# A change to a kernel

A Trainium2 kernel in raw Bass. Each change is traced through the code before it is run; then its result is given, and at the end why.

## The inputs

From the reference program:

~~~python
kernel_name = 'mk_xattn_ffn_d4_seqx_r4_756ab0'
~~~

The reference program's inputs, by name, type and shape:

~~~text
x: float32 [16, 256, 256]
ctx_2048: float32 [16, 256, 512]
itok_Bx1_68_817: int32 [16, 1]
mask_BxS2_if0: int32 [16, 256]
mask_BxS2_ik0: int32 [16, 256]
mask_BxS2_fk1: float32 [16, 256]
L0_xattn_b: float32 [256]
L0_ffn_router_w: float32 [256, 8]
L0_ffn_w1: float32 [8, 256, 1024]
L0_ffn_w2: float32 [8, 1024, 256]
L0_ffn_bias: float32 [1, 1, 256]
L1_xattn_W_in: float32 [256, 256]
L1_xattn_b_in: float32 [256]
L1_xattn_g_res: float32 [256]
L1_xattn_g_init: float32 [512]
L1_ffn_gate_w: float32 [8, 256]
L1_ffn_w_gate: float32 [8, 256, 352]
L1_ffn_w_up: float32 [8, 256, 352]
L1_ffn_w_down: float32 [8, 352, 256]
L1_ffn_sw_gate: float32 [256, 352]
L1_ffn_sw_up: float32 [256, 352]
L1_ffn_sw_down: float32 [352, 256]
L1_ffn_shared_gate_w: float32 [1, 256]
L2_xattn_b: float32 [1]
L2_ffn_n1_w: float32 [256]
L2_ffn_n2_w: float32 [256]
L2_ffn_wq: float32 [256, 256]
L2_ffn_wk: float32 [256, 256]
L2_ffn_wv: float32 [256, 256]
L2_ffn_wo: float32 [256, 256]
L2_ffn_qn_w: float32 [16]
L2_ffn_kn_w: float32 [16]
L2_ffn_gate_w: float32 [4, 256]
L2_ffn_e0_up: float32 [512, 256]
L2_ffn_e0_down: float32 [256, 512]
L2_ffn_e1_w1: float32 [512, 256]
L2_ffn_e1_w2: float32 [512, 256]
L2_ffn_e1_down: float32 [256, 512]
L2_ffn_e2_l1: float32 [512, 256]
L2_ffn_e2_l2: float32 [512, 512]
L2_ffn_e2_l3: float32 [512, 512]
L2_ffn_e2_l4: float32 [256, 512]
L2_ffn_e3_down: float32 [256, 256]
L2_ffn_e3_up: float32 [512, 256]
L2_ffn_e3_out: float32 [256, 512]
L3_xattn_W_src: float32 [512, 512]
L3_xattn_b_src: float32 [512]
L3_xattn_W_tgt: float32 [256, 256]
L3_xattn_b_tgt: float32 [256]
L3_xattn_W_out: float32 [256, 512]
L3_xattn_b_out: float32 [256]
L3_ffn_weight: float32 [256, 256]
L3_ffn_bias: float32 [256]
~~~

## The kernel

This version passes the check below. Parts that the changes do not touch are left out, as marked.

~~~python
from contextlib import ExitStack
import numpy as np
import concourse.bass as bass
from concourse import mybir
P = 128
F32 = mybir.dt.float32
BF16 = mybir.dt.bfloat16
I32 = mybir.dt.int32
U32 = mybir.dt.uint32
ALU = mybir.AluOpType
ACT = mybir.ActivationFunctionType
AX = mybir.AxisListType
F16 = mybir.dt.float16
B, S, D = 16, 256, 256
DC = 512
NT = B * S // P
TB = S // P
# ... lines 18 to 48 left out
    def sb(self, name, shape, dt=F32):
        return self.stack.enter_context(self.nc.sbuf_tensor(f"{self.name}_{name}", shape, dt))
    def ps(self, name, shape=(P, 512), dt=F32):
        return self.stack.enter_context(self.nc.psum_tensor(f"{self.name}_{name}", list(shape), dt))
    def sem(self, name):
        s = self.nc.alloc_semaphore(name=f"{self.name}_{name}")
        self.sems.append(s)
        return s
def bc(ap, n):
    return ap.unsqueeze(2).to_broadcast([ap.shape[0], ap.shape[1], n])
class Norm:
# ... lines 60 to 70 left out
    def place(self, st):
# ... lines 72 to 81 left out
        if self.by_act:
            self.rooted_in = [st.sem(f"n_rooted_in{i}") for i in range(2)]
            self.turn = st.sb("n_turn", [P, NT])
# ... lines 85 to 99 left out
    def rooted(self, eng, q, which=0):
        if self.given is None:
            eng.wait_ge(self.roots[which], q + 1)
        elif q == self.NQ - 1:
# ... lines 104 to 106 left out
    def gather(self, dve, t):
        dve.wait_ge(self.stats_done, t + 1)
        self.nc.vector.bn_aggr(self.mv[:, t, :], self.stats[:, t, :]).then_inc(self.mv_done, 1)
        if t % self.GQ == self.GQ - 1:
            dve.wait_ge(self.mv_done, t + 1)
            g = slice(t + 1 - self.GQ, t + 1)
            self.nc.vector.tensor_scalar(self.sq[:, g], self.mv[:, g, 1], LN_EPS, None, ALU.add
                                         ).then_inc(self.root_in[0], 1)
    def invert(self, dve, which, q):
        if self.by_act:
            nc, g = self.nc, slice(q * self.GQ, (q + 1) * self.GQ)
            a, r, w = (self.sq, self.sq2)[which][:, g], (self.rstd, self.rstd2)[which][:, g], self.turn[:, g]
# ... lines 119 to 124 left out
    def act_root(self, act, which, q):
        if self.by_act and q < self.NQ:
            g = slice(q * self.GQ, (q + 1) * self.GQ)
# ... lines 128 to 130 left out
    def statistics(self, dve, q):
# ... lines 132 to 138 left out
        g = slice(q * self.GQ, (q + 1) * self.GQ)
# ... lines 140 to 147 left out
    def second(self, dve, q):
        if self.double:
            nc, g = self.nc, slice(q * self.GQ, (q + 1) * self.GQ)
# ... lines 151 to 155 left out
    def apply(self, dve, q):
        nc, g = self.nc, slice(q * self.GQ, (q + 1) * self.GQ)
# ... lines 158 to 161 left out
        elif self.live is not None:
# ... lines 163 to 188 left out
    def on_vector(self, dve, before=lambda dve, q: None, after=lambda dve: None):
# ... lines 190 to 229 left out
    def root(self, pool, which, q):
        if which == 0 or self.double:
            g = slice(q * self.GQ, (q + 1) * self.GQ)
            if self.given is None:
                pool.wait_ge(self.root_in[which], q + 1)
            elif which == 1:
# ... lines 236 to 239 left out
    def on_pool(self, pool, before=lambda pool, q: None):
# ... lines 241 to 292 left out
    def hi_part(self, act, n):
        act.wait_ge(self.t_turned, n + 1)
        self.nc.scalar.activation(self.turned[0][:, :, n * S:(n + 1) * S],
                                  self.ps[n % 4][:, :, :, :].rearrange("p k u q -> p k (u q)"), ACT.Copy
# ... lines 297 to 334 left out
def attention_stage(nc, g, name, heads, kv, q_res, out_res, keys=None, causal=False, clears=(), moments=None):
    dh = D // heads
    rows = 1024 // heads
    per = P // rows
    aux = 3 * dh
    vw = 2 * dh
    G = P // vw
    HALF = heads // 2
    NH = 2 * B
# ... lines 344 to 351 stand in the diff
    query_from = [0, P] if causal else [0, 0]
    t_at = [0, S]
    used = sum(key_to)
    bias = None if keys is None else g.bias[keys]
    with Stage(nc, name) as st:
        kvb = st.sb("kv", [P, 2, TB, 2 * D])
# ... lines 358 to 364 stand in the diff
        oT = [st.sb(f"oT{i}", [P, 2, S]) for i in range(2)]
        pf = [st.sb(f"pf{i}", [P, TB * S]) for i in range(NPF)]
# ... lines 367 to 378 stand in the diff
            cut, mask_set = st.sem("cut"), st.sem("mask_set")
# ... lines 380 to 386 stand in the diff
        scoredT, probs, weighed = st.sem("scoredT"), st.sem("probs"), st.sem("weighed")
        summed, o_back, o_recip = st.sem("summed"), st.sem("o_back"), st.sem("o_recip")
        o_mul, o_done = st.sem("o_mul"), st.sem("o_done")
        if moments is not None:
            moments.place(st)
        if clears:
            per_step = [c.shape[0] // B // P for c in clears]
            zeros = st.sb("zeros", [P, max(per_step), 2 * D], F16)
            zeros_set = st.sem("zeros_set")
            cleared = [st.sem(f"cleared{i}") for i in range(len(clears))]
        n_consts = 3 + (1 if bias else 0)
        all_consts = n_consts + (2 if bias else 1)
        def slots():
            for j in range(-6, NH + 5):
                for i in range(HALF):
                    yield j, i, j * HALF + i
        def words(v):
            return v[:, :, :, :].rearrange("p t h r -> p (t h r)").bitcast(F32)
# ... lines 405 to 410 stand in the diff
                        if b >= 2:
                            sp.wait_ge(v_set, b - 1)
                        sp.dma_start(kvb[:, b % 2, :, :], kv[b, :, :].rearrange("(t p) d -> p t d", p=P)
                                     ).then_inc(kv_in[b % 2], 16)
# ... lines 415 to 419 left out
                            sp.dma_start(c[b * m * P:(b + 1) * m * P, :].rearrange("(p r) d -> p r d", p=P),
                                         zeros[:, 0:m, :]).then_inc(done, 16)
                    h = j - 1
                    if i == COPY_AT and 0 <= h < NH:
# ... lines 424 to 431 stand in the diff
            def _(pool):
                nc.gpsimd.memset(words(ks[0]), 0.0).then_inc(consts, 1)
                nc.gpsimd.tensor_copy(ident_h[:, :], g.ident[:, :]).then_inc(consts, 1)
                pool.wait_ge(consts, 1)
                nc.gpsimd.memset(ks[0][:, :, :, aux + 2:aux + 3], -1.0).then_inc(consts, 1)
                if bias:
                    pool.wait_ge(blank, 1)
                    nc.gpsimd.memset(qs[0][:, :, :, aux:aux + 2], 1.0).then_inc(consts, 1)
                def stack(b, part):
# ... lines 441 to 443 left out
                    sq, sk = qs[b % 2], ks[b % 2]
                    if part == 0:
                        pool.wait_ge(kv_in[b % 2], (b // 2 + 1) * 16)
                        if b == 0:
                            pool.wait_ge(consts, n_consts)
                        elif b == 1:
                            pool.wait_ge(blank, 3)
                            nc.gpsimd.memset(ks[1][:, :, :, aux + 2:aux + 3], -1.0).then_inc(consts, 1)
# ... lines 452 to 458 stand in the diff
                        nc.gpsimd.tensor_copy(sk[:, :, :, 0:dh], k).then_inc(k_hi, 1)
                        if bias:
                            for r in range(2):
                                nc.gpsimd.tensor_copy(
                                    sk[:, :, :, aux + r],
                                    bias[r][:, b * TB:(b + 1) * TB].unsqueeze(2).to_broadcast([P, TB, heads]))
                    elif part == 2:
# ... lines 466 to 468 left out
                    elif part == 3:
                        nc.gpsimd.tensor_copy(sk[:, :, :, 2 * dh:3 * dh], sk[:, :, :, 0:dh])
                    elif part == 4:
# ... lines 472 to 474 left out
                    elif part == 5:
                        nc.gpsimd.tensor_tensor(out=sk[:, :, :, dh:2 * dh], in0=k, in1=sk[:, :, :, 0:dh],
                                                op=ALU.subtract).then_inc(stacked, 1)
# ... lines 478 to 498 left out
                for j, i, n in slots():
                    b = (j + 4) // 2
                    if not causal and i == 0 and j % 2 == 0 and 0 <= b < B:
                        for part in range(7):
                            stack(b, part)
                    if causal and 0 <= n - LAG < N:
                        cut_late(n - LAG)
                    part = (j % 2 * HALF + i) // 2
                    if causal and i % 2 == 0 and part < 7 and 0 <= b < B:
                        stack(b, part)
                        if b == 0 and part == 6:
                            make_mask()
                    if i == HALF - 1 and out_res is None and 0 <= j - 4 < NH:
# ... lines 512 to 516 left out
            @block.tensor
            def _(pe):
                pe.wait_ge(consts, n_consts)
                def score(n, u):
                    h = n // HALF
# ... lines 522 to 533 stand in the diff
                def scoreT(n, u):
                    h = n // HALF
                    j, r0 = n % HALF // per, n % per * rows
                    if u == 0:
                        if n % HALF == 0:
                            pe.wait_ge(nm_in[h % 2], (h // 2 + 1) * 16 * per)
                        if n >= 2:
# ... lines 541 to 547 stand in the diff
                    h, b = w // 2, w // 4
                    if c == 0:
                        pe.wait_ge(cut if causal else probs, (w + 1) * G)
                        if w % 4 == 0:
                            pe.wait_ge(v_set, b + 1)
                        if w % 2 == 0 and h >= 2:
                            pe.wait_ge(o_mul, h - 1)
                    for lane in range(G):
                        n = w * G + lane
                        m = pe.matmul(O_ps[h % 2][lane * vw:(lane + 1) * vw, w % 2, query_from[c]:S],
                                      va[b % VR][:, c, n % heads, :],
                                      pf[n % NPF][:, t_at[c]:t_at[c] + S - query_from[c]],
# ... lines 560 to 593 stand in the diff
                    for s in range(2):
                        for u in range(TB):
                            m = pe.transpose(B_ps[h % 2][:, s * TB + u, :], oT[h % 2][:, s, u * P:u * P + P],
                                             g.ident[:, :])
                    m.then_inc(o_back, 1)
                for j, i, n in slots():
                    for u in range(TB):
                        if 0 <= n < N:
                            score(n, u)
                        if 0 <= n - LAG < N:
                            scoreT(n - LAG, u)
                    for c in range(TB):
                        w = n - LAG - G - 1 - c * APART
                        if w % G == 0 and 0 <= w < N:
                            weigh(w // G, c)
                    if i == BACK_AT and 0 <= j - 4 < NH:
# ... lines 610 to 625 stand in the diff
                    if h >= 2:
                        act.wait_ge(o_back, h - 1)
                    nc.scalar.activation(oT[h % 2][:, :, :], O_ps[h % 2][:, :, :], ACT.Copy).then_inc(summed, 1)
                def exps(n):
                    act.wait_ge(scoredT, n + 1)
                    if n >= NPF:
# ... lines 632 to 639 stand in the diff
                        exps(n - LAG)
            @block.vector
            def _(dve):
                nc.vector.memset(words(qs[0]), 0.0).then_inc(blank, 1)
                dve.wait_ge(blank, 1)
                first = q_res[:, 0:TB, :].rearrange("p t (h d) -> p t h d", d=dh)
                nc.vector.tensor_copy(qs[0][:, :, :, 0:dh], first).then_inc(q_first, 1)
                nc.vector.memset(words(ks[1]), 0.0).then_inc(blank, 1)
                dve.wait_ge(q_first, 1)
                nc.vector.tensor_copy(qs[0][:, :, :, dh:2 * dh], qs[0][:, :, :, 0:dh])
                nc.vector.tensor_tensor(qs[0][:, :, :, 2 * dh:3 * dh], first, qs[0][:, :, :, 0:dh], ALU.subtract
                                        ).then_inc(q_first, 1)
                nc.vector.memset(words(qs[1]), 0.0).then_inc(blank, 1)
                for v in va:
# ... lines 654 to 672 stand in the diff
                        if n >= 2:
                            dve.wait_ge(maxed, n - 1)
                        for u in range(TB):
                            m = nc.vector.tensor_tensor_reduce(
                                masked[n % 2][u][:, 0:key_to[u]], ps[:, s_at[u]:s_at[u] + key_to[u]],
                                mq[:, S - key_to[u]:S], 1.0, -3.0e38, ALU.add, ALU.max, mx[h % 2][:, u, i:i + 1])
                    else:
                        m = nc.vector.tensor_reduce(mx[h % 2][:, :, i], ps[:, :].rearrange("p (u k) -> p u k", u=TB),
                                                    AX.X, ALU.max)
                    m.then_inc(maxed, 1)
                def copy_max(h):
# ... lines 684 to 690 stand in the diff
                    sums = B_ps[h % 2].rearrange("p s (g e) -> p s g e", e=vw)
                    dve.wait_ge(o_back, h + 1)
                    if h:
                        dve.wait_ge(o_mul, h)
# ... lines 695 to 708 left out
                def stat_at(j):
                    b = (j - 6) // 2
                    if heads == 8:
                        return {2: (b, 0), 3: (b, 1)} if j % 2 == 0 else {}
                    if j == NH + 4:
# ... lines 714 to 721 stand in the diff
                        divide(j - 4)
                    if 0 <= n < N:
                        maxima(n)
                    if i == DIV_AT and heads == 16 and 0 <= j - 4 < NH:
# ... lines 726 to 817 left out
def turn_stage(nc, g, name, src, hi, lo, fetch=()):
    with Stage(nc, name) as st:
        ps = [st.ps(f"ps{i}", [P, KD, TB, P]) for i in range(4)]
        turned, hi_done, lo_done = st.sem("turned"), st.sem("hi_done"), st.sem("lo_done")
        fetched = st.sem("fetched")
        with nc.Block() as block:
# ... lines 824 to 839 left out
            def _(act):
                for n in range(NT // TB):
                    act.wait_ge(turned, n + 1)
                    nc.scalar.activation(hi[:, :, n * S:(n + 1) * S],
                                         ps[n % 4][:, :, :, :].rearrange("p k u q -> p k (u q)"), ACT.Copy
# ... lines 845 to 852 left out
def route_stage(nc, g, name, hi, lo, w, experts, c, kind, shared=False, to=None):
    E = experts
    n_cols = E + (1 if shared else 0)
    with Stage(nc, name) as st:
        wh, wl = st.sb("wh", [P, KD, n_cols], F16), st.sb("wl", [P, KD, n_cols], F16)
# ... lines 858 to 875 left out
        consts, step = st.sem("consts"), st.sem("step")
        w_split, logits, exp_in, exps = st.sem("w_split"), st.sem("logits"), st.sem("exp_in"), st.sem("exps")
        oh_done, ranks = st.sem("oh_done"), st.sem("ranks")
        with nc.Block() as block:
            @block.gpsimd
            def _(pool):
                nc.gpsimd.iota(order_i[:, :], pattern=[[-1, E]], base=E, channel_multiplier=0).then_inc(consts, 1)
                nc.gpsimd.memset(ones_b[:, :], 1.0).then_inc(consts, 1)
                nc.gpsimd.memset(zero[:, :], 1.0).then_inc(consts, 1)
                nc.gpsimd.iota(block_i[:, :], pattern=[[1, BLOCKS]], base=0, channel_multiplier=0
                               ).then_inc(consts, 1)
                nc.gpsimd.iota(lane_i[:, :], pattern=[[1, 1]], base=0, channel_multiplier=1).then_inc(consts, 1)
                pool.wait_ge(consts, 5)
                nc.gpsimd.affine_select(out=before_b[:, :], in_=ones_b[:, :], compare_op=ALU.is_gt, fill=0.0,
                                        base=0, pattern=[[1, P]], channel_multiplier=-1).then_inc(consts, 1)
                nc.gpsimd.tensor_copy(order[:, :], order_i[:, :]).then_inc(consts, 1)
                nc.gpsimd.tensor_copy(block_no[:, :], block_i[:, :]).then_inc(consts, 1)
                nc.gpsimd.tensor_copy(lane[:, :], lane_i[:, :]).then_inc(consts, 1)
            @block.tensor
            def _(pe):
# ... lines 896 to 904 left out
                if to is not None:
                    pe.wait_ge(consts, 9)
# ... lines 907 to 918 left out
            def _(dve):
# ... lines 920 to 941 left out
                dve.wait_ge(consts, 9)
# ... lines 943 to 1029 left out
class Layer:
    def __init__(self, fin, fout, func, gated=False):
        self.kt = [(k, min(P, fin - k)) for k in range(0, fin, P)]
        self.chunks = [(f, min(P, fout - f)) for f in range(0, fout, P)]
        self.fin, self.fout, self.func, self.gated = fin, fout, func, gated
class Expert:
    def __init__(self, hidden, fout_from, loads):
# ... lines 1037 to 1044 left out
        self.n_chunks = 2 * sum(len(l.chunks) for l in hidden)
        self.n_units = 2 * (len(hidden) + 1)
class Unit:
    def __init__(self, n, i, l, a, at, ready, free):
        self.n, self.i, self.l, self.a = n, i, l, a
        self.at, self.ready, self.free = at, ready, free
class Piece:
    def __init__(self, mat, slot, n, src, dst, cols, rows):
        self.mat, self.slot, self.n = mat, slot, n
        self.src, self.dst, self.cols, self.rows = src, dst, cols, rows
def experts_stage(nc, g, name, hi, lo, c, experts, rows_out=None, packed=None, send=None, bias=None, moments=None, pack=None, pour=None, raw=None):
# ... lines 1056 to 1065 left out
    RING = 4 if packed is None else 6
# ... lines 1067 to 1074 left out
    for first in range(0, NE, 1 if packed is None else 2):
        ex = experts[first]
        for i in range(NPAIR):
            split_to = {}
            for l in range(len(ex.hidden) + 1):
                for a in range(2):
# ... lines 1081 to 1085 left out
                    if l < len(ex.hidden):
                        lay = ex.hidden[l]
                        plan.append(Unit(n, i, l, a, chunk, ready, reads_of.get(key)))
                        for _ in lay.chunks:
                            wide = 2 if lay.gated and packed is None else 1
                            if bank + wide > 4:
                                bank = 0
                            used = list(range(bank, bank + wide))
                            bank = (bank + wide) % 4
# ... lines 1095 to 1110 left out
    for n, ex in enumerate(experts):
        at = 0
        for rows_, width in ex.mats if packed is None else ():
            full, rest = rows_ // P * width, rows_ % P
            slot = at_stage % NSTG
            for p in range(0, full, CUT):
                pieces.append(Piece(at_stage, slot, n, p, at + p, min(CUT, full - p), P))
            if rest:
                pieces.append(Piece(at_stage, slot, n, full, at + full, width, rest))
# ... lines 1120 to 1122 left out
            at += full + (width if rest else 0)
# ... lines 1124 to 1126 left out
    of_expert = [[k for k, p in enumerate(pieces) if p.n == n] for n in range(NE)] + [[]]
    with Stage(nc, name) as st:
        w_all = [st.sb(f"w{i}", [P, 2 * v], F16) for i, v in enumerate(cols)]
# ... lines 1130 to 1135 left out
        hh = [[st.sb(f"hh{a}{i}", [P, FT, gn], F16) for i in range(n_hbuf)] for a in range(2)]
        hl = [[st.sb(f"hl{a}{i}", [P, FT, gn], F16) for i in range(n_hbuf)] for a in range(2)]
# ... lines 1138 to 1141 left out
        if not by_pe:
            Y = [st.ps(f"Y{i}") for i in range(gt)]
            xT = [st.sb(f"xT{i}", [P, 2, KD, gn], F16) for i in range(RING if by_dma else 0)]
        else:
            pairs = [st.ps(f"Y{i}") for i in range(2)]
            Y = [pairs[u % 2][:, u // 2 * D:(u // 2 + 1) * D] for u in range(gt)]
            T = [st.ps(f"T{i}", [P, 2, KD, 2, P], F16) for i in range(2)]
            rb = [st.sb(f"rb{i}", [P, gt, 2 * D], F16) for i in range(RING)]
            xT = [st.sb(f"xT{i}", [P, 2, KD, gn], F16) for i in range(2)]
            ident_h = st.sb("ident_h", [P, P], F16)
# ... lines 1152 to 1170 left out
        for un in plan:
            ex = experts[un.n]
            if un.l < len(ex.hidden):
                for _ in ex.hidden[un.l].chunks:
# ... lines 1175 to 1190 left out
        with nc.Block() as block:
            @block.sync
            def _(sp):
                def load(n):
                    ex = experts[n]
                    for m, (a, b) in enumerate(ex.mats):
# ... lines 1197 to 1208 left out
                def store(n):
                    for a in range(2) if packed is None else (n % 2,):
                        at = n * tiles + (a * gt if packed is None else 0)
                        sp.wait_ge(added, at + gt)
                        sp.dma_start(rows_out[at * P:(at + gt) * P, :].rearrange("(t p) d -> p t d", p=P),
# ... lines 1214 to 1228 left out
                for n in range(NE):
# ... lines 1230 to 1233 left out
                    elif n == 0:
# ... lines 1235 to 1256 left out
            def _(pool):
                if by_pe:
                    nc.gpsimd.tensor_copy(ident_h[:, :], g.ident[:, :]).then_inc(ident_set, 1)
# ... lines 1260 to 1286 left out
            def _(pe):
                def turn(b):
                    if not by_pe or b >= BLKS:
                        return
                    pe.wait_ge(rows_in[b % RING], (b // RING + 1) * 16)
                    for j in range(HALVES):
                        h = b * HALVES + j
                        if h >= 2:
                            pe.wait_ge(copied, h - 1)
                        for r in range(2):
                            for k in range(KD):
                                for u in range(2):
                                    m = pe.transpose(T[h % 2][:, r, k, u, :],
                                                     rb[b % RING][:, 2 * j + u, r * D + k * P:r * D + (k + 1) * P],
                                                     ident_h[:, :])
                        m.then_inc(turned, 1)
                if by_pe:
                    pe.wait_ge(ident_set, 1)
                turn(0)
                turn(1)
                for un in plan:
                    ex, par, a = experts[un.n], un.n % NW, un.a
                    lay, m0 = layer_of(un), first_of_layer(ex, un.l)
                    if un.i == 0 and (a == 0 or packed is not None):
# ... lines 1311 to 1313 left out
                        elif un.l == 0:
# ... lines 1315 to 1317 left out
                    if un.l < len(ex.hidden):
# ... lines 1319 to 1325 left out
                        for f, (f0, fn) in enumerate(lay.chunks):
                            q = un.at + f
# ... lines 1328 to 1332 left out
                            for v, bank in enumerate(pair_of(q, lay)):
                                at, wd = place(ex, m0 + v), ex.mats[m0 + v][1]
                                k_all, done = 3 * len(lay.kt), 0
                                for W, x_hi in ((wh, True), (wh, False), (wl, True)):
                                    for k, (k0, kn) in enumerate(lay.kt):
                                        if un.l:
                                            X = (hh if x_hi else hl)[a][(un.l - 1) % n_hbuf][0:kn, k, :]
                                        elif raw is not None:
# ... lines 1341 to 1343 left out
                                        mm = pe.matmul(bank[0:fn, :],
                                                       W[par][0:kn, at + k * wd + f0:at + k * wd + f0 + fn], X,
# ... lines 1346 to 1348 left out
                    else:
                        at, wd = place(ex, m0), ex.mats[-1][1]
                        for u in range(gt):
                            t = un.at + u
# ... lines 1353 to 1355 left out
                            for W, x_hi in ((wh, True), (wh, False), (wl, True)):
                                for k, (k0, kn) in enumerate(lay.kt):
                                    X = (hh if x_hi else hl)[a][(un.l - 1) % n_hbuf]
                                    mm = pe.matmul(Y[u][:, 0:wd], X[0:kn, k, u * P:u * P + P],
                                                   W[par][0:kn, at + k * wd:at + (k + 1) * wd],
# ... lines 1361 to 1363 left out
                    turn(next_block(un))
            @block.scalar
            def _(act):
                def convert(k):
# ... lines 1368 to 1371 left out
                    nc.scalar.activation(wh[p.n % 2][0:p.rows, p.dst:p.dst + p.cols],
                                         wf[p.slot][0:p.rows, p.src:p.src + p.cols], ACT.Copy, scale=WS
                                         ).then_inc(w_hi, 1)
                def copy(b):
                    if not by_pe or b >= BLKS:
                        return
                    for j in range(HALVES):
                        h = b * HALVES + j
                        act.wait_ge(turned, h + 1)
                        nc.scalar.activation(xT[b % 2][:, :, :, j * 2 * P:(j + 1) * 2 * P],
                                             T[h % 2][:, :, :, :, :].rearrange("p r k u q -> p r k (u q)"), ACT.Copy
# ... lines 1383 to 1407 left out
            def _(dve):
# ... lines 1409 to 1419 left out
                for un in plan:
# ... lines 1421 to 1438 left out
                    for u in range(gt):
# ... lines 1440 to 1445 left out
                        else:
                            row = t - un.n * tiles
                            if pour is not None and un.n == 0:
                                dve.wait_ge(poured, row + 1)
# ... lines 1450 to 1511 left out
def linear_stage(nc, g, name, parts, cols, post, held, gained=False, begin=None, prepare=None, finish=None, moments=None):
    wf, gain_sb, vec = held
    KT = sum(w for _, _, w in parts)
    with Stage(nc, name) as st:
        wh, wl = st.sb("wh", [P, KT, cols], F16), st.sb("wl", [P, KT, cols], F16)
        ps = [st.ps(f"ps{i}") for i in range(4)]
# ... lines 1518 to 1521 left out
        with nc.Block() as block:
            @block.scalar
            def _(act):
                if gained:
                    act.wait_ge(w_scaled, KT)
                nc.scalar.activation(wh[:, :, :], wf[:, :, :], ACT.Copy, scale=WS).then_inc(w_hi, 1)
# ... lines 1528 to 1539 left out
            def _(pe):
                pe.wait_ge(w_lo, 1)
                for t in range(NT):
                    if t >= 4:
                        pe.wait_ge(posted, t - 3)
                    q, total, at = 0, 3 * KT, 0
# ... lines 1546 to 1577 left out
def ready(st, mats, gain=None, vector=None, cols=None):
    rows = sum(m.shape[0] for m in mats)
    a, b = cols or (0, mats[0].shape[1])
    wf = st.sb("ready_w", [P, rows // P, b - a])
    fetch, at = [], 0
# ... lines 1583 to 1598 left out
class Depool:
    RING, GROUP = 8, 2
    def __init__(self, g, ctx, lens, gain, bias, out):
        self.g, self.ctx, self.lens_in, self.gain_src, self.bias_src, self.out = g, ctx, lens, gain, bias, out
    def place(self, st):
# ... lines 1604 to 1606 left out
        self.row_i, self.row = st.sb("p_row_i", [P, S], I32), st.sb("p_row", [P, S])
# ... lines 1608 to 1627 left out
        self.loaded, self.consts, self.step0 = st.sem("p_loaded"), st.sem("p_consts"), st.sem("p_step0")
# ... lines 1629 to 1655 left out
    def begin_pool(self, pool):
        nc = self.g.nc
        nc.gpsimd.iota(self.row_i[:, :], pattern=[[1, S]], base=0, channel_multiplier=0).then_inc(self.consts, 1)
        nc.gpsimd.iota(self.pos_i[:, :], pattern=[[P, TB]], base=0, channel_multiplier=1).then_inc(self.consts, 1)
        nc.gpsimd.memset(self.eye2[:, :, :], 0.0).then_inc(self.consts, 1)
        pool.wait_ge(self.consts, 3)
        nc.gpsimd.affine_select(out=self.eye2[:, :, :], in_=self.eye2[:, :, :], compare_op=ALU.not_equal, fill=1.0,
                                base=0, pattern=[[P, TB], [-1, S]], channel_multiplier=1).then_inc(self.consts, 1)
# ... lines 1664 to 1733 left out
    def begin_vector(self, dve):
# ... lines 1735 to 1753 left out
        dve.wait_ge(self.consts, 4)
        nc.vector.tensor_copy(self.row[:, :], self.row_i[:, :]).then_inc(self.step0, 1)
# ... lines 1756 to 1803 left out
def qkv_stage(nc, g, name, hi, lo, wf, q_gain, k_gain, q, k_rows, kv, xin):
    HEADS, dh, QT, QN, AHEAD = 16, D // 16, 4, NT // 4, 3
    scale = dh ** -0.5
    with Stage(nc, name) as st:
# ... lines 1808 to 1822 left out
        with nc.Block() as block:
            @block.sync
            def _(sp):
# ... lines 1826 to 1828 left out
                rows = kv.rearrange("b (u p) n -> (b u) p n", p=P)
# ... lines 1830 to 1834 left out
                for t in range(NT):
                    sp.wait_ge(v_left, t + 1)
                    sp.dma_start(rows[t, :, D:2 * D], vb[t % 4][:, :]).then_inc(v_kept[t % 4], 16)
# ... lines 1838 to 1863 left out
            def _(act):
                nc.scalar.activation(wh[:, :, :], wf[:, :, :], ACT.Copy, scale=WS).then_inc(w_hi, 1)
# ... lines 1866 to 1947 left out
def fp8_stage(nc, g, io, xn, out):
    GQ = 8
    with Stage(nc, "fp8") as st:
        wf, wq = st.sb("wf", [P, KD, D]), st.sb("wq", [P, KD, D], BF16)
        bias = st.sb("bias", [P, D])
        mx, amax, am = (st.sb(n, [P, 2]) for n in ("mx", "amax", "am"))
        scl, inv, left, part, am_hi, am_lo, s_hi, s_lo = (st.sb(n, [P, 2]) for n in (
# ... lines 1955 to 1964 left out
        loaded, maxed, all_max, ident_set = st.sem("loaded"), st.sem("maxed"), st.sem("all_max"), st.sem("ident_set")
# ... lines 1966 to 1968 left out
        pick, rows = st.sb("pick", [P, P], BF16), st.sb("rows", [P, D], BF16)
# ... lines 1970 to 1972 left out
        with nc.Block() as block:
# ... lines 1974 to 1984 left out
            def _(pool):
                nc.gpsimd.tensor_copy(ident_b[:, :], g.ident[:, :]).then_inc(ident_set, 1)
                nc.gpsimd.memset(pick[:, :], 0.0).then_inc(row_set, 1)
                nc.gpsimd.memset(rows[:, :], 0.0).then_inc(row_set, 1)
# ... lines 1989 to 1992 left out
                pool.wait_ge(maxed, 2)
# ... lines 1994 to 1996 left out
            def _(dve):
# ... lines 1998 to 2002 left out
                nc.vector.tensor_reduce(mx[:, 0:1], xn[:, :, :].rearrange("p t d -> p (t d)"), AX.X, ALU.max,
                                        apply_absolute_value=True).then_inc(maxed, 1)
                dve.wait_ge(loaded, 32)
                nc.vector.tensor_reduce(mx[:, 1:2], wf[:, :, :].rearrange("p t d -> p (t d)"), AX.X, ALU.max,
                                        apply_absolute_value=True).then_inc(maxed, 1)
# ... lines 2008 to 2033 left out
                for r in range(3):
                    at = slice(32 * r, 32 * r + 1)
# ... lines 2036 to 2081 left out
            def _(act):
# ... lines 2083 to 2090 left out
                for t in range(NT):
# ... lines 2092 to 2096 left out
                    nc.scalar.activation(xqT[t % 2][:, :, :], T[t % 2][:, :, :], ACT.Copy).then_inc(copied, 1)
# ... lines 2098 to 2107 left out
        self.xn, self.to, self.rows = xn, to, rows
# ... lines 2109 to 2205 left out
class Project:
    RING = 4
    def __init__(self, ctx, w, bias, out, mask):
        self.ctx, self.w, self.bias, self.out, self.mask = ctx, w, bias, out, mask
    def place(self, st, g):
        KC, N = DC // P, 2 * D
# ... lines 2212 to 2249 left out
    def on_tensor(self, pe):
        KC, N = DC // P, 2 * D
        def turn(t):
            if t % TB == 0:
                pe.wait_ge(self.ctx_in[t // TB % 3], (t // TB // 3 + 1) * 16)
            if t >= 2:
                pe.wait_ge(self.hi_done, t - 1)
                pe.wait_ge(self.lo_done, t - 1)
            for k in range(KC):
                m = pe.transpose(self.T[t % 2][:, k, :], self.cb[t // TB % 3][:, t % TB, k * P:k * P + P],
                                 self.g.ident[:, :])
            m.then_inc(self.turned, 1)
# ... lines 2262 to 2278 left out
    def on_scalar(self, act):
        nc = self.g.nc
        act.wait_ge(self.w_in, 16)
        nc.scalar.activation(self.wh[:, :, :], self.wf[:, :, :], ACT.Copy, scale=WS).then_inc(self.w_hi, 1)
        act.wait_ge(self.b_in, 32)
        nc.scalar.activation(self.bh[:, :], self.bf[:, :], ACT.Copy, scale=WS).then_inc(self.w_hi, 1)
# ... lines 2285 to 2318 left out
def combine_stage(nc, g, name, to, rows, norm, project=None, fetch=()):
# ... lines 2320 to 2399 left out
class Pack:
# ... lines 2401 to 2424 left out
        for (a, b), at, load in zip(self.mats, self.places, self.loads):
# ... lines 2426 to 2431 left out
    def store(self, sp, e):
        sp.wait_ge(self.w_lo, e + 1)
        at = (self.first + e) * P
        sp.dma_start(self.packed[at:at + P, :], self.wp[e % 2][:, :]).then_inc(self.stored[e % 2], 16)
# ... lines 2436 to 2462 left out
def router_columns(st, router, shared=None):
# ... lines 2464 to 2469 left out
def capacity_layer(nc, g, io, deps):
    n_rows, rows = g.rows0.shape[0], g.rows0
# ... lines 2472 to 2488 left out
def gated_layer(nc, g, io):
    n_rows, rows = g.rows1.shape[0], g.rows1
# ... lines 2491 to 2509 left out
def self_layer(nc, g, io):
    MASKED = 64
    kv = nc.dram_tensor("self_kv", (B, S, 2 * D), F32).ap()
# ... lines 2513 to 2585 left out
def build(nc, io, out):
    g = Shared()
    with Stage(nc, "all") as st:
# ... lines 2589 to 2596 left out
        g.rows0 = nc.dram_tensor("rows0", (2 * E0 * CAP, 2 * D), F16).ap()
        g.rows1 = nc.dram_tensor("rows1", (BLOCKS * BT, 2 * D), F16).ap()
        g.packed = nc.dram_tensor("packed", (E1 * P, 2 * sum(-(-a // P) * b for a, b in GATED_MATS)), F16).ap()
# ... lines 2600 to 2669 left out
~~~

## The check

Each version is built for the chip and then run in the instruction-level simulator with its race detector on. The run must end, and the outputs must be finite and agree with the reference within bounds. A version can fail by a data race, a semaphore race, a deadlock, NaN or inf, wrong values, a read of memory that it has not written, or a refusal by the build. The simulator fills memory that was never written with NaN and refuses most reads of bytes that still belong to an earlier tile.

## Change 1, to the kernel above

~~~diff
--- before.py
+++ after.py
@@ -344,8 +344,13 @@
     N = B * heads
     LAG = heads + 1
     RING, VR, NPF = 6, 5, 3 * G
-    BACK_AT, MAX_AT, TURN_Q_AT, TURN_K_AT = (1, 2, 5, 7) if heads == 16 else (1, 1, 3, 3)
-    COPY_AT, DIV_AT, KEYS_AT, SUM_AT = (3, 2, 1, 5) if heads == 16 else (2, 3, 1, 3)
+    wide = heads == 16
+    SB = 3 if wide else 2
+    BACK_AT, MAX_AT, TURN_Q_AT, TURN_K_AT = (1, 2, 4, (5, 7)) if wide else (1, 1, 3, (3,))
+    COPY_AT, DIV_AT, KEYS_AT, SUM_AT = (3, 2, ((2, 6), (1, 1)), 5) if wide else (2, 3, ((1, 1),), 3)
+    PARTS = len(TURN_K_AT)
+    QP = 1 if wide else 2
+    CP = 4 // PARTS
     APART = G // 2 if heads == 16 else 0
     key_to = [P, S] if causal else [S, S]
     s_at = [0, key_to[0]]
@@ -358,7 +363,7 @@
         qs = [st.sb(f"qs{i}", [P, TB, heads, rows], F16) for i in range(2)]
         ks = [st.sb(f"ks{i}", [P, TB, heads, rows], F16) for i in range(2)]
         va = [st.sb(f"va{r}", [P, TB, heads, vw]) for r in range(VR)]
-        qT = [st.sb(f"qT{i}", [P, 4, S], F16) for i in range(RING)]
+        qT = [st.sb(f"qT{i}", [P, 8, S], F16) for i in range(RING // 2)]
         kT = [st.sb(f"kT{i}", [P, 4, S], F16) for i in range(RING)]
         mx = [st.sb(f"mx{i}", [P, TB, HALF], F16) for i in range(2)]
         nmT = [st.sb(f"nmT{i}", [HALF, S], F16) for i in range(2)]
@@ -367,12 +372,12 @@
         rs = st.sb("rs", [P, 2 * TB, G])
         on = [st.sb(f"on{i}", [P, 2, TB, P // 2]) for i in range(2)]
         ident_h = st.sb("ident_h", [P, P], F16)
-        S_ps = [st.ps(f"S{i}") for i in range(2)]
+        S_ps = [st.ps(f"S{i}") for i in range(SB)]
         ST_ps = [st.ps(f"ST{i}") for i in range(2)]
         O_ps = [st.ps(f"O{i}", [P, 2, S]) for i in range(2)]
         B_ps = [o[:, :, :].rearrange("p s (u q) -> p (s u) q", u=TB) for o in O_ps]
-        MH_ps = [st.ps(f"M{i}", [P, 8, P], F16) for i in range(2)]
-        N_ps = MH_ps[0]
+        K_ps = st.ps("K", [P, 6 if wide else 8, P], F16)
+        N_ps = K_ps[0:HALF, 4:6, :] if wide else st.ps("N", [HALF, TB, P], F16)[:, :, :]
         if causal:
             mq = st.sb("mq", [P, S])
             masked = [[st.sb(f"masked{i}{u}", [P, S]) for u in range(TB)] for i in range(2)]
@@ -380,7 +385,8 @@
         kv_in = [st.sem(f"kv_in{i}") for i in range(2)]
         consts, v_ones, blank, q_first = st.sem("consts"), st.sem("v_ones"), st.sem("blank"), st.sem("q_first")
         k_hi, v_set, stacked = st.sem("k_hi"), st.sem("v_set"), st.sem("stacked")
-        chunks, q_turned, k_turned = st.sem("chunks"), st.sem("q_turned"), st.sem("k_turned")
+        chunks, k_turned = st.sem("chunks"), st.sem("k_turned")
+        q_in = [st.sem(f"q_in{i}") for i in range(2)]
         scored, maxed = st.sem("scored"), st.sem("maxed")
         nm_turned, nm_rows = st.sem("nm_turned"), st.sem("nm_rows")
         nm_in = [st.sem(f"nm_in{i}") for i in range(2)]
@@ -405,6 +411,25 @@
         with nc.Block() as block:
             @block.sync
             def _(sp):
+                def turn_queries(b, a):
+                    if a == 0:
+                        sp.wait_ge(stacked, b + 1)
+                    if a == 0 and b == 0:
+                        sp.wait_ge(q_first, 2)
+                        sp.wait_ge(consts, n_consts)
+                    elif a == 0 and b == 1:
+                        sp.wait_ge(consts, all_consts)
+                    elif a == 0:
+                        sp.wait_ge(q_in[b % 2], b // 2 * 32 * QP)
+                    else:
+                        sp.wait_ge(q_in[b % 2], b // 2 * 32 * QP + 32)
+                    if a == 0 and b >= RING // 2:
+                        sp.wait_ge(scoredT, (b - RING // 2 + 1) * heads)
+                    v = qs[b % 2][:, :, :, :].rearrange("p t h r -> p t (h r)")
+                    c = slice(a * 8 // QP, (a + 1) * 8 // QP)
+                    for u in range(TB):
+                        sp.dma_start_transpose(qT[b % (RING // 2)][:, c, u * P:u * P + P],
+                                               v[:, u, c.start * P:c.stop * P]).then_inc(q_in[b % 2], 16)
                 for j, i, n in slots():
                     b = (j + 6) // 2
                     if i == 0 and j % 2 == 0 and 0 <= b < B:
@@ -424,8 +449,11 @@
                         sp.wait_ge(nm_rows, h + 1)
                         for a in range(per):
                             row = a * rows + aux + 2
-                            sp.dma_start(qT[h % RING][row:row + 1, 0:HALF // per, :], nmT[h % 2][a:HALF:per, :]
-                                         ).then_inc(nm_in[h % 2], 16)
+                            c0 = h % 2 * 4
+                            sp.dma_start(qT[h // 2 % (RING // 2)][row:row + 1, c0:c0 + HALF // per, :],
+                                         nmT[h % 2][a:HALF:per, :]).then_inc(nm_in[h % 2], 16)
+                    if i == TURN_Q_AT and 0 <= j + 2 < NH and j % 2 < QP:
+                        turn_queries((j + 2) // 2, j % 2)
                 for i in range(len(clears)):
                     sp.wait_ge(cleared[i], 16 * B)
             @block.gpsimd
@@ -452,7 +480,8 @@
                             if bias:
                                 nc.gpsimd.memset(qs[1][:, :, :, aux:aux + 2], 1.0).then_inc(consts, 1)
                         else:
-                            pool.wait_ge(chunks, 4 * (b - 1))
+                            pool.wait_ge(chunks, 2 * PARTS * (b - 1))
+                            pool.wait_ge(q_in[b % 2], b // 2 * 32 * QP)
                         if b:
                             nc.gpsimd.tensor_copy(sq[:, :, :, 0:dh], q).then_inc(k_hi, 1)
                     elif part == 1:
@@ -522,12 +551,13 @@
                     j, r0 = n % HALF // per, n % per * rows
                     if u == 0:
                         if n % HALF == 0:
-                            pe.wait_ge(q_turned, h + 1)
-                            pe.wait_ge(k_turned, h + 1)
-                        if n >= 2:
-                            pe.wait_ge(maxed, n - 1)
-                    m = pe.matmul(S_ps[n % 2][:, s_at[u]:s_at[u] + key_to[u]],
-                                  qT[h % RING][r0:r0 + rows, j, u * P:u * P + P],
+                            b = h // 2
+                            pe.wait_ge(q_in[b % 2], b // 2 * 32 * QP + 32 * min(h % 2 + 1, QP))
+                            pe.wait_ge(k_turned, (h + 1) * PARTS)
+                        if n >= SB:
+                            pe.wait_ge(maxed, n - SB + 1)
+                    m = pe.matmul(S_ps[n % SB][:, s_at[u]:s_at[u] + key_to[u]],
+                                  qT[h // 2 % (RING // 2)][r0:r0 + rows, h % 2 * 4 + j, u * P:u * P + P],
                                   kT[h % RING][r0:r0 + rows, j, 0:key_to[u]], start=True, stop=True)
                     if u == TB - 1:
                         m.then_inc(scored, 1)
@@ -541,7 +571,7 @@
                             pe.wait_ge(probs, n - 1)
                     m = pe.matmul(ST_ps[n % 2][:, t_at[u]:t_at[u] + S - query_from[u]],
                                   kT[h % RING][r0:r0 + rows, j, u * P:u * P + P],
-                                  qT[h % RING][r0:r0 + rows, j, query_from[u]:S], start=True, stop=True)
+                                  qT[h // 2 % (RING // 2)][r0:r0 + rows, h % 2 * 4 + j, query_from[u]:S], start=True, stop=True)
                     if u == TB - 1:
                         m.then_inc(scoredT, 1)
                 def weigh(w, c):
@@ -560,34 +590,29 @@
                                       start=(c == 0), stop=(c == TB - 1))
                     if c == TB - 1:
                         m.then_inc(weighed, 1)
-                def turn(h, i):
-                    v = (qs, ks)[i][h // 2 % 2][:, :, :, :].rearrange("p t h r -> p t (h r)")
-                    for c in range(4):
-                        for u in range(TB):
-                            j = h % 2 * 4 + c
-                            m = pe.transpose(MH_ps[i][:, c * TB + u, :], v[:, u, j * P:j * P + P], ident_h[:, :])
-                    m.then_inc(chunks, 1)
-                def turn_queries(h):
+                def turn_keys(h, part):
                     b = h // 2
                     pe.wait_ge(stacked, b + 1)
-                    if b == 0:
-                        pe.wait_ge(q_first, 2)
-                    elif b == 1:
+                    if b == 1:
                         pe.wait_ge(consts, all_consts)
-                    if h >= 3:
+                    if h or part:
+                        pe.wait_ge(k_turned, h * PARTS + part)
+                    if wide and h >= 3:
                         pe.wait_ge(nm_rows, h - 2)
-                    if h:
-                        pe.wait_ge(q_turned, h)
-                    turn(h, 0)
-                def turn_keys(h):
-                    if h:
-                        pe.wait_ge(k_turned, h)
-                    turn(h, 1)
+                    v = ks[b % 2][:, :, :, :].rearrange("p t h r -> p t (h r)")
+                    for c in range(CP):
+                        for u in range(TB):
+                            j = h % 2 * 4 + part * CP + c
+                            m = pe.transpose(K_ps[:, c * TB + u, :], v[:, u, j * P:j * P + P], ident_h[:, :])
+                    m.then_inc(chunks, 1)
                 def turn_max(h):
                     pe.wait_ge(maxed, (h + 1) * HALF)
-                    pe.wait_ge(q_turned, min(h + 3, NH))
+                    if h:
+                        pe.wait_ge(nm_rows, h)
+                    if wide:
+                        pe.wait_ge(k_turned, min(h + 3, NH) * PARTS)
                     for u in range(TB):
-                        m = pe.transpose(N_ps[0:HALF, u, :], mx[h % 2][:, u, :], ident_h[:, :])
+                        m = pe.transpose(N_ps[:, u, :], mx[h % 2][:, u, :], ident_h[:, :])
                     m.then_inc(nm_turned, 1)
                 def turn_back(h):
                     pe.wait_ge(summed, h + 1)
@@ -610,16 +635,16 @@
                         turn_back(j - 4)
                     if i == MAX_AT and 0 <= j - 1 < NH:
                         turn_max(j - 1)
-                    if i == TURN_Q_AT and 0 <= j + 2 < NH:
-                        turn_queries(j + 2)
-                    if i == TURN_K_AT and 0 <= j + 2 < NH:
-                        turn_keys(j + 2)
+                    if i in TURN_K_AT and 0 <= j + 2 < NH:
+                        turn_keys(j + 2, TURN_K_AT.index(i))
             @block.scalar
             def _(act):
-                def copy_keys(h):
-                    act.wait_ge(chunks, 2 * h + 2)
-                    nc.scalar.activation(kT[h % RING][:, :, :],
-                                         MH_ps[1][:, :, :].rearrange("p (c u) q -> p c (u q)", c=4), ACT.Copy
+                def copy_keys(h, part):
+                    act.wait_ge(chunks, h * PARTS + part + 1)
+                    if h >= RING and part == 0:
+                        act.wait_ge(scoredT, (h - RING + 1) * HALF)
+                    nc.scalar.activation(kT[h % RING][:, part * CP:(part + 1) * CP, :],
+                                         K_ps[:, 0:CP * TB, :].rearrange("p (c u) q -> p c (u q)", c=CP), ACT.Copy
                                          ).then_inc(k_turned, 1)
                 def copy_sums(h):
                     act.wait_ge(weighed, 2 * h + 2)
@@ -632,8 +657,9 @@
                         act.wait_ge(weighed, (n - NPF) // G + 1)
                     nc.scalar.activation(pf[n % NPF][:, 0:used], ST_ps[n % 2][:, 0:used], ACT.Exp).then_inc(probs, 1)
                 for j, i, n in slots():
-                    if i == KEYS_AT and 0 <= j + 1 < NH:
-                        copy_keys(j + 1)
+                    for part, (ahead, at) in enumerate(KEYS_AT):
+                        if i == at and 0 <= j + ahead < NH:
+                            copy_keys(j + ahead, part)
                     if i == SUM_AT and 0 <= j - 3 < NH:
                         copy_sums(j - 3)
                     if 0 <= n - LAG < N:
@@ -654,19 +680,12 @@
                     nc.vector.memset(v[:, :, :, :], 1.0).then_inc(v_ones, 1)
                 if clears:
                     nc.vector.memset(zeros[:, :, :], 0.0).then_inc(zeros_set, 1)
-                def copy_queries(h):
-                    dve.wait_ge(chunks, 2 * h + 1)
-                    if h >= RING:
-                        dve.wait_ge(scoredT, (h - RING + 1) * HALF)
-                    nc.vector.tensor_copy(qT[h % RING][:, :, :],
-                                          MH_ps[0][:, :, :].rearrange("p (c u) q -> p c (u q)", c=4)
-                                          ).then_inc(q_turned, 1)
                 def maxima(n):
                     h, i = n // HALF, n % HALF
                     dve.wait_ge(scored, n + 1)
                     if i == 0 and h >= 2:
                         dve.wait_ge(nm_turned, h - 1)
-                    ps = S_ps[n % 2]
+                    ps = S_ps[n % SB]
                     if causal:
                         if n == 0:
                             dve.wait_ge(mask_set, 2)
@@ -684,7 +703,7 @@
                     dve.wait_ge(nm_turned, h + 1)
                     if h >= 2:
                         dve.wait_ge(nm_in[h % 2], h // 2 * 16 * per)
-                    nc.vector.tensor_copy(nmT[h % 2][:, :], N_ps[0:HALF, 0:TB, :].rearrange("p u q -> p (u q)")
+                    nc.vector.tensor_copy(nmT[h % 2][:, :], N_ps.rearrange("p u q -> p (u q)")
                                           ).then_inc(nm_rows, 1)
                 def divide(h):
                     b = h // 2
@@ -714,8 +733,6 @@
                         return {5: (b, 0), 6: (b, 1)}
                     return {5: (b, j % 2)}
                 for j, i, n in slots():
-                    if i == 0 and 0 <= j + 1 < NH:
-                        copy_queries(j + 1)
                     if i == COPY_AT and 0 <= j - 1 < NH:
                         copy_max(j - 1)
                     if i == DIV_AT and heads == 8 and 0 <= j - 4 < NH:
~~~

### Trace

1. Hunks, in order.
- Constants: `wide`, `SB` (3 or 2), `TURN_K_AT`, `KEYS_AT`, `PARTS` (2 or 1), `QP` (1 or 2), `CP` (2 or 4).
- `qT`: six `[P, 4, S]` become three `[P, 8, S]`.
- PSUM: `S_ps` has SB banks; `MH_ps` becomes `K_ps`; `N_ps` is a slice of it (wide) or its own tensor.
- Semaphores: `q_turned` goes, `q_in[2]` comes.
- Sync: new `turn_queries` by DMA transpose; the `nm` DMA is re-indexed.
- Pool: new waits before refilling `qs`/`ks`.
- PE: `score`, `scoreT`, `turn_keys`, `turn_max` altered; query transposes removed.
- ACT: `copy_keys` in parts, with a `scoredT` wait.
- DVE: `copy_queries` removed; `maxima` uses `n % SB`; `copy_max` reads the new `N_ps`.

2. Space. `qT` was 6·4·256·2 = 12288 B per partition and is now 3·8·256·2 = 12288 B. PSUM wide: S 3, ST 2, O 2 banks = 14336 B, plus `K_ps` 6·128·2 = 1536 B in the eighth bank. Narrow: 6 banks, `K_ps` 2048 B, N 2·128·2 = 512 B. Previously eight full banks were taken, so any unseen PSUM use by `moments` had no room before either. No tensor straddles a bank.

3. Is the chunk indexing right? Wide: heads 16, rows 64, per 2, HALF 8. Head 11 of a block has h%2 = 1 and n%HALF = 3, so j = 1 and r0 = 64; `h % 2 * 4 + j` = 5, and head 11 starts at row 704 = 5·128 + 64. The nm rows go to `c0:c0 + HALF // per` = 4:8. Narrow: rows 128, per 1, so head 5 gives chunk 5. Both agree.

4. Is the transpose operand legal? `sp.dma_start_transpose(qT[...][:, c, u * P:u * P + P], v[:, u, c.start * P:c.stop * P])` is issued from SP, F16, 128 partitions, into SBUF. The Trainium skill's DMA page asks for exactly these: HWDGE, a 2-byte dtype, a partition count in 16s, SBUF destination, 32-byte alignment. Slices start at multiples of 256 B. The input is [128, 1024] or [128, 512]; the output is [128, 8, 128] or [128, 4, 128], equal in element count. That the builder maps column c·128+p to `out[p, c, :]` is not shown; it is the natural block order. All these transposes use one queue, so the two-stream corruption does not arise within the printed stage.

5. Are the transposes' sources ready? SP waits `stacked` ≥ b+1. For b = 0 it adds `q_first` ≥ 2 (the DVE hi/lo parts) and `consts` ≥ n_consts. For b = 1 it adds `all_consts`, which covers the second memset of the bias columns; `blank` 3 was waited by Pool ahead of `stacked`. For b ≥ 2 only Pool refills `qs`. Part 4 is unprinted, but the old PE transposes took their query parts behind the same `stacked` count, incremented by a later Pool instruction on the same partitions. No source gap is visible.

6. Does `q_in` count unambiguously? Wide, b = 0: two DMAs, total 32. b = 2 waits `q_in[0]` ≥ 32 before adding to 64; b = 30 does not exist (B = 16, last b = 15, wait 7·32 = 224). PE at h = 0 and h = 1 waits 32; at h = 4 waits 64. Narrow, b = 2: a = 0 waits 64, a = 1 waits 96; PE at h = 4 waits 96, at h = 5 waits 128. Since no later group begins before its predecessor is full, each threshold demands both DMAs of its group, as the skill's rule on shared DMA semaphores needs.

7. Can a refill overtake a reader? Pool at b = 2 waits `chunks` ≥ 2·PARTS and `q_in[0]` ≥ 32·QP: keys of h = 0 and 1 and all query transposes of b = 0 are done. `qT` slot for b = 3 waits `scoredT` ≥ heads, every scoreT of b = 0; scores precede on PE. The old nm writes are also behind it, because scoreT waits `nm_in`.

8. Does the nm row land after its transpose? The chain is q_in → score → maxed → turn_max → nm_rows → nm DMA. In narrow form, a = 1 writes chunks 4 to 7 and h even's row lands in 0 to 3; the bytes differ. The order closes through `pe.wait_ge(q_in[b % 2], ...)`.

9. Could the wide shared bank collide? At slot j: ACT i=1 copies keys (j+1, part 1). PE i=2 `turn_max(j-1)` waits `k_turned` ≥ 2(j+2), so all ACT reads issued so far are done, and `nm_rows` ≥ j-1. DVE i=3 reads `N_ps`. PE i=5 `turn_keys(j+2, 0)` waits `nm_rows` ≥ j, so DVE has finished, and `k_turned` ≥ 2(j+2). ACT i=6 reads it; PE i=7 waits `k_turned` ≥ 2(j+2)+1. First trip: turn_keys 0, 1, 2 run at j = -2..0 before any turn_max; turn_max(0) waits 6 and h = 3 waits `nm_rows` 1. At the end `min(h + 3, NH) * PARTS` caps at 64. Each pair of engines is ordered on that bank. Key indices 0..3 and max 4..5 do not overlap.

10. Narrow `N_ps` lost the old `q_turned` ordering. `pe.wait_ge(nm_rows, h)` orders the next turn_max after the DVE read, and `K_ps` is a different bank.

11. `S_ps` with three buffers: score(3) waits `maxed` ≥ 1, so maxima(0) is done. `masked[n % 2]` keeps its own `maxed` wait.

12. `kT`: copy_keys(6, 0) waits `scoredT` ≥ HALF, so h = 0 is fully used. Score of h waits `k_turned` ≥ (h+1)·PARTS, both parts. This replaces the indirect protection the removed DVE copy gave.

13. Is there a cycle? Wide SP at (j, 4), j even, waits `scoredT` ≥ 8j-16; PE passes that at slot 8j, having needed `q_in` issued at j-2 and nm rows issued by j-2. Narrow SP at (j, 3) waits 4j-8, reached by PE at slot 4j. `stacked` b+1 comes from Pool at slot 2b-4 (or 2b-3 causal), SP asks at 2b-2. Pool's `q_in` wait for b-2 was issued by SP at 2b-6 or 2b-5. Within a slot the bank chain runs ACT 1, PE 2, DVE 3, PE 5, ACT 6, PE 7, always forward. ACT at i=6 needs exps(8j+5-17) earlier, whose scoreT PE issues before i=7. No backward edge appears.

14. Leftovers: no printed line still names `MH_ps`, `q_turned` or a two-argument chunk count. The omitted causal, moments and output lines cannot be checked here.

15. Forecast: nothing traced leads to a fault. The riskiest new access is the SP transpose into a `qT` slot still read by PE; `sp.wait_ge(scoredT, (b - RING // 2 + 1) * heads)` closes it. Residual doubt lies in how the builder takes an SBUF-to-SBUF transpose with a three-dimensional output. A pass is expected.

Verdict before the run: it passes the check (chance of passing: 77 in 100).

### Result

The version passed the check. It also gave the right result on a Trainium2 chip.

## Why change 1 passed

A near version failed with a data race:

~~~text
PsumBankConflict: PSUM bank conflict (core 0): PE WRITE(l0a_K) and the earlier Activation READ(l0a_K) both use PSUM bank 7, partitions 0-31, and nothing orders them: the earlier instruction is Activation instruction #27 and engine PE is only synchronized with Activation instructions through #26.
Prior Instruction I-3827 : ACT Activation wait:S[l0a_chunks]>=6 out=[dt.float16@l0a_kT2_set+512:[[1024, 128], [1, 512]]] in=[dt.float16@l0a_K_set:[[768, 128], [1, 512]], 0, 1, 0] func=ActivationFunctionType.Copy  update:S[l0a_k_turned]++1
[cut]
~~~

From that version to this one:

~~~diff
--- before.py
+++ after.py
@@ -598,4 +598,6 @@
                     if h or part:
                         pe.wait_ge(k_turned, h * PARTS + part)
+                    if wide and h >= 3:
+                        pe.wait_ge(nm_rows, h - 2)
                     v = ks[b % 2][:, :, :, :].rearrange("p t h r -> p t (h r)")
                     for c in range(CP):
@@ -608,4 +610,6 @@
                     if h:
                         pe.wait_ge(nm_rows, h)
+                    if wide:
+                        pe.wait_ge(k_turned, min(h + 3, NH) * PARTS)
                     for u in range(TB):
                         m = pe.transpose(N_ps[:, u, :], mx[h % 2][:, u, :], ident_h[:, :])
~~~

The riskiest place is the wide case, where `N_ps = K_ps[0:HALF, 4:6, :]` puts the key transposes and the maxima transpose in one PSUM bank. PE writes it, Activation reads it in `copy_keys`, and the vector engine reads it in `copy_max`.

The near version's message shows a PE write against an Activation read that waited for `chunks` ≥ 6. That is `copy_keys(2, 1)`, since 2·2+1+1 = 6, issued at j = 1, i = 1. The PE instruction is cut off; it is likely `turn_max(0)` at j = 1, i = 2, since `turn_keys(3, 0)` already waits `k_turned` ≥ 6. Different columns do not help: the skill's PSUM page says two engines must be kept apart by bank and quadrant.

The added `pe.wait_ge(k_turned, min(h + 3, NH) * PARTS)` gives 6 for h = 0, exactly that copy's increment. The other added line, `pe.wait_ge(nm_rows, h - 2)`, holds `turn_keys(3, 0)` until `copy_max(0)` has read. What its absence alone would do is not run. The deciding rule comes from the skill page and is confirmed by the message.

The trace in hindsight. The forecast was right. Step 9 decided it: it takes ACT i=1, PE i=2, DVE i=3, PE i=5, ACT i=6, PE i=7 and finds a wait at each handover. Its counts recount correctly: 2(j+2) covers part 1 of key j+1, and the cap is 32·2 = 64.

The last sentence of step 12 is false. The removed `copy_queries(h)` did not guard `kT`: no printed wait put the old `copy_keys(h)` behind it, and Activation's own earlier `act.wait_ge(scoredT, n + 1)` in `exps` already asks for more than `(h - RING + 1) * HALF`. 

Step 4 guessed that the column block order of the SBUF transpose is the natural one; the pass in the simulator and the right result on the chip settle that for this kernel. Step 5 leaned on the unprinted part 4 and on the old order behind `stacked`. Step 14 named the unprinted causal, moments and output lines.

To carry over. When two transposes are packed into different columns of one PSUM bank, check that every write by one engine waits for the other engines' latest reads anywhere in that bank and quadrant, not only of its own columns.
